# A change to a kernel

A Trainium2 kernel in Tile. Each change is traced through the code before it is run; then its result is given, and at the end why.

## The inputs

The reference program's inputs, by name, type and shape:

~~~text
x: float32 [1, 48, 48, 768]
L0_conv_qkv_w: float32 [768, 2304]
L0_conv_qkv_b: float32 [2304]
L0_conv_proj_w: float32 [768, 768]
L0_conv_proj_b: float32 [768]
L0_conv_rel_pos_h: float32 [95, 64]
L0_conv_rel_pos_w: float32 [95, 64]
L0_conv_ln1_g: float32 [768]
L0_conv_ln1_b: float32 [768]
L0_conv_ln2_g: float32 [768]
L0_conv_ln2_b: float32 [768]
L0_conv_mlp_w1: float32 [768, 3072]
L0_conv_mlp_b1: float32 [3072]
L0_conv_mlp_w2: float32 [3072, 768]
L0_conv_mlp_b2: float32 [768]
L1_conv_w1: float32 [2, 8, 96, 96]
L1_conv_b1: float32 [2, 8, 96]
L1_conv_w2: float32 [2, 8, 96, 96]
L1_conv_b2: float32 [2, 8, 96]
~~~

## The kernel

This version passes the check below. Parts that the changes do not touch are left out, as marked.

~~~python
from contextlib import ExitStack
from collections import deque
from functools import partial
import concourse.bass as bass
import concourse.tile as tile
from concourse import mybir
from concourse.bass import ds, ts
from concourse._compat import with_exitstack
F32 = mybir.dt.float32
F32R = mybir.dt.float32r
I32 = mybir.dt.int32
AF = mybir.ActivationFunctionType
# ... lines 13 to 16 left out
P = 128
HW = 48
T = HW * HW
NT = T // P
C = 768
NC = C // P
HD = 64
SG = 768
FF = 4 * C
# ... lines 26 to 29 left out
BS = C // NB
CH = C // 2
# ... lines 32 to 39 left out
def block_then_afno(
    ctx: ExitStack,
# ... lines 42 to 66 left out
):
# ... lines 68 to 73 left out
    const = ctx.enter_context(tc.tile_pool(name="const", bufs=1))
    ident = const.tile([P, P], F32, name="ident")
    vec = const.tile([P, V_N], F32, name="vec")
    eps = const.tile([P, 1], F32, name="eps")
    nc.vector.memset(eps, 1e-5)
# ... lines 79 to 82 left out
    dram = ctx.enter_context(tc.tile_pool(name="scratch", bufs=1, space=DRAM))
# ... lines 84 to 90 left out
    v_d = dram.tile([T, C], F32, name="v_d")
    oT = dram.tile([C, T], F32, name="oT")
    stat_d = [dram.tile([12, P], F32, name=f"stat_d{p}") for p in range(T // TB)]
    den_d = dram.tile([NC * (T // G), 2 * G], F32, name="den_d")
    big1 = ctx.enter_context(tc.tile_pool(name="big1", bufs=1))
    main = big1.tile([P, NT * C], F32, name="main")
    x1 = main.rearrange("p (t c) -> p t c", t=NT)
# ... lines 98 to 100 left out
    def normalise(pool, src, hat=None, made=None):
        stats = pool.tile([P, 2, 6], F32, name="stats")
        for i in range(2):
            nc.vector.bn_stats(stats[:, i, :], src[:, ts(i, C // 2)])
        mv = pool.tile([P, 2], F32, name="mv")
        nc.vector.bn_aggr(mv, stats.rearrange("p a b -> p (a b)"))
        rstd = pool.tile([P, 1], F32, name="rstd")
        nc.scalar.activation(rstd, mv[:, 1:2], AF.Sqrt, bias=eps)
        nc.vector.reciprocal(rstd, rstd)
        if hat is None:
            hat = pool.tile([P, C], F32, name="hat", bufs=4)
        last = nc.vector.tensor_scalar(hat, src, mv[:, 0:1], rstd, ALU.subtract, ALU.mult)
        if made is not None:
            made.append(last)
        return hat
    def transposed(psum, hats, dst, g, gcol, bcol, tag):
        for c in range(NC):
            tp = psum.tile([P, G], F32, name="tp", tag=tag)
            for i, hat in enumerate(hats):
                nc.tensor.transpose(tp[:, ts(i, P)], hat[:, ts(c, P)], ident)
            if c % 2:
                nc.scalar.activation(
                    dst[:, c, ts(g, G)], tp, AF.Identity, bias=col(bcol + c), scale=col(gcol + c)
                )
            else:
                nc.vector.tensor_scalar(
                    dst[:, c, ts(g, G)], tp, col(gcol + c), col(bcol + c), ALU.mult, ALU.add
                )
    def left(eng, a11, a12, a21, a22, s):
        eng.tensor_tensor(s[0], a21, a22, ALU.add)
        eng.tensor_tensor(s[1], s[0], a11, ALU.subtract)
        eng.tensor_tensor(s[2], a12, s[1], ALU.subtract)
        eng.tensor_tensor(a21, a11, a21, ALU.subtract)
    def right(eng, b11, b12, b21, b22, t):
        eng.tensor_tensor(t[0], b12, b11, ALU.subtract)
        eng.tensor_tensor(t[1], b22, t[0], ALU.subtract)
        eng.tensor_tensor(t[2], b21, t[1], ALU.subtract)
        eng.tensor_tensor(b12, b22, b12, ALU.subtract)
    def sums_of_tokens(xt, xs, piece=None):
# ... lines 140 to 142 left out
        for i, (dst, a, b) in enumerate(steps):
            if piece is None or piece == min(i, 2):
                nc.vector.tensor_tensor(dst, a, b, ALU.subtract)
    def parts_of_tokens(xt, xs, at=slice(None)):
# ... lines 147 to 152 left out
    with ExitStack() as flag_scope:
        flag_pool = flag_scope.enter_context(tc.tile_pool(name="flag", bufs=1))
# ... lines 155 to 161 left out
        with ExitStack() as att:
            cst = att.enter_context(tc.tile_pool(name="att_const", bufs=1))
            relT = cst.tile([P, 2, 2, 112], F32, name="relT")
            select = cst.tile([P, 2, P], F32R, name="select")
            r_pool = att.enter_context(tc.tile_pool(name="att_r", bufs=2))
            b_pool = att.enter_context(tc.tile_pool(name="att_b", bufs=3))
# ... lines 168 to 176 left out
            def two_parts(hi, lo, src):
# ... lines 178 to 184 left out
                nc.vector.tensor_tensor(lo, both, hi.bitcast(F32), ALU.subtract)
# ... lines 186 to 250 left out
            def constants(step):
# ... lines 252 to 257 left out
                else:
                    nc.vector.tensor_scalar(relT, relT, HD**0.5, None, ALU.mult)
                    nc.vector.tensor_copy(select, raw)
            def queries_keys_values(qkv):
# ... lines 262 to 276 left out
                wpool = qkv.enter_context(tc.tile_pool(name="qkv_w", bufs=1))
                stage = qkv.enter_context(tc.tile_pool(name="qkv_out", bufs=7))
                upool = qkv.enter_context(tc.tile_pool(name="qkv_u", bufs=2))
                ln1 = qkv.enter_context(tc.tile_pool(name="ln1", bufs=3))
                psum = qkv.enter_context(tc.tile_pool(name="ps_qkv", bufs=1, space=PSUM))
                small_banks(qkv.enter_context(tc.tile_pool(name="ps_q", bufs=1, space=PSUM)), 2)
                wv = wpool.tile([P, NC, C], F32, name="wv")
                wvs = wpool.tile([P, 3, 3, CH], F32, name="wvs")
                def weights_of_values(k):
                    nc.sync.dma_start(
                        out=wv[:, :, ts(k, CH)],
                        in_=qkv_w[:, ds(2 * C + k * CH, CH)].rearrange("(c p) f -> p c f", p=P),
# ... lines 289 to 295 left out
                def weights_of(pr, slot, behind=None):
                    w, ws = pairs[slot]
                    for i in range(2):
                        load = nc.sync.dma_start(
                            out=w[:, :, i],
                            in_=qkv_w[:, ds(i * C + pr * P, P)].rearrange("(c p) f -> p c f", p=P),
# ... lines 302 to 316 left out
                def arrive(g):
                    x3 = b_pool.tile([P, 3, C], F32, name="x3", tag="terms")
# ... lines 319 to 321 left out
                normalised = []
                def normal(t):
                    x3 = arrived[t // 3]
                    normalise(ln1, x3[:, t % 3], x3[:, t % 3], normalised)
                def gathered(p):
                    st = ln1.tile([P, 2, 6], F32, name="st", bufs=2)
                    nc.scalar.activation(st[:, 1], stats[p][:, 1], AF.Sqrt, bias=eps)
                    nc.vector.reciprocal(st[:, 1], st[:, 1])
                    nc.vector.tensor_copy(st[:, 0], stats[p][:, 0])
                    stats[p] = st
                def written(p):
                    bank = small_bank()
                    nc.tensor.transpose(
                        bank[:12, :P], stats[p].rearrange("p k t -> p (k t)"), ident
# ... lines 336 to 339 left out
                stats, spread = {}, {}
                def measured(t):
                    p, i = divmod(t, 6)
                    if i == 0:
                        stats[p] = ln1.tile([P, 2, 6], F32, name="stats_of", bufs=2)
                    src = arrived[t // 3][:, t % 3]
                    parts = ln1.tile([P, 2, 6], F32, name="stats")
                    for k in range(2):
                        nc.vector.bn_stats(parts[:, k, :], src[:, ts(k, C // 2)])
                    nc.vector.bn_aggr(stats[p][:, :, i], parts.rearrange("p a b -> p (a b)"))
# ... lines 350 to 363 left out
                def centred(p, c):
                    a = tokens[p][0][:, c]
                    nc.gpsimd.tensor_tensor(a, a, spread[p][:, 0], ALU.subtract)
                def scaled(p, c):
                    a = tokens[p][0][:, c]
                    nc.vector.scalar_tensor_tensor(
                        a, a, col(V_LN1G + c), spread[p][:, 1], ALU.mult, ALU.mult
                    )
                    nc.scalar.activation(a, a, AF.Identity, bias=col(V_LN1B + c))
                def token_sum(p, i):
# ... lines 374 to 379 left out
                    nc.vector.tensor_tensor(dst, a, b, ALU.subtract)
# ... lines 381 to 384 left out
                def channels_first(g):
                    xt, x3 = tokens[0][0], arrived[g]
                    for c0 in range(0, NC, 2):
# ... lines 388 to 393 left out
                        nc.vector.tensor_scalar(
                            xt[:, c0, ts(g % 2, G)], tp[0],
                            col(V_LN1G + c0), col(V_LN1B + c0), ALU.mult, ALU.add,
                        )
                        nc.scalar.activation(
                            xt[:, c0 + 1, ts(g % 2, G)], tp[1], AF.Identity,
                            bias=col(V_LN1B + c0 + 1), scale=col(V_LN1G + c0 + 1),
                        )
                def seven(product):
# ... lines 403 to 406 left out
                    m1 = upool.tile([P, G], F32, name="m1")
                    nc.scalar.copy(m1, made(0, 1, True))
                    u = upool.tile([P, G], F32, name="u")
                    nc.vector.tensor_tensor(u, made(1, 6, True), m1, ALU.add)
                    u7 = upool.tile([P, G], F32, name="u7")
                    nc.vector.tensor_tensor(u7, made(2, 7, True), u, ALU.add)
                    yield 2, 2, made(3, 5, True), u7
                    yield 1, 1, made(0, 2, False), None
                    yield 2, 1, made(2, 4, False), u
                    yield 1, 2, made(3, 3, False), u
                def queries_and_keys(p, pr, w, ws):
# ... lines 418 to 431 left out
                    for i, j, bank, other in seven(product):
                        bias = col((V_QB, V_KB)[i - 1] + pr)
                        o = stage.tile([P, G], F32, name="o")
                        if other is None:
                            nc.scalar.activation(o, bank, AF.Identity, bias=bias)
                        else:
                            nc.vector.scalar_tensor_tensor(o, bank, bias, other, ALU.add, ALU.add)
# ... lines 439 to 475 left out
                for p in range(T // TB):
                    work = [(0, pr) for pr in range(NC)] + [(1, i) for i in range(3)]
                    if p == 1:
                        work = work[NC:] + work[:NC]
                    elif p == 2:
                        work = work[:1] + work[NC:] + work[1:NC]
                    orders.append(work)
                pairs_left = [i for work in orders for kind, i in work if kind == 0]
                ahead = [weights_of(pairs_left.pop(0), i, normalised[2 + 2 * i]) for i in range(2)]
                slot = 0
                for p in range(T // TB):
# ... lines 487 to 490 left out
                    part_by_part = ExitStack()
                    part_by_part.enter_context(
                        tc.manual_schedule(
                            engines={
                                mybir.EngineType.DVE, mybir.EngineType.Activation,
                                mybir.EngineType.Pool,
# ... lines 497 to 499 left out
                    for n, (kind, i) in enumerate(orders[p]):
# ... lines 501 to 523 left out
                        if p < 2 and n in (2, 3):
                            for t in range(3):
                                measured(6 * (p + 1) + 3 * (n - 2) + t)
# ... lines 527 to 541 left out
                    part_by_part.close()
            with tc.manual_schedule(engines={mybir.EngineType.PE, mybir.EngineType.SP}):
                with ExitStack() as qkv:
                    queries_keys_values(qkv)
                psum = att.enter_context(tc.tile_pool(name="ps_att", bufs=1, space=PSUM))
                small_banks(psum, 1)
                kv_b = att.enter_context(tc.tile_pool(name="att_kv_b", bufs=1))
                o_pool = att.enter_context(tc.tile_pool(name="att_o", bufs=2))
# ... lines 550 to 602 left out
                def inverses(pr, c):
# ... lines 604 to 608 left out
                    nc.vector.reciprocal(rden, den[:ND, :32])
# ... lines 610 to 635 left out
                def scaled(keep):
                    while len(to_scale) > keep:
# ... lines 638 to 640 left out
                        nc.vector.tensor_tensor(
                            by_rows(o), by_blocks(ot), by_blocks(spread), ALU.mult
# ... lines 643 to 649 left out
                def between(pr, c, acc):
                    last = pr == NC - 1
                    work = {
# ... lines 653 to 656 left out
                    if last and c > 2:
                        work[5] += [partial(spread_out, 0), partial(scaled, 1), stored]
                    else:
                        work[5] += [partial(spread_out, 1), partial(scaled, 1)]
                    if c < 3:
                        work[0] = [partial(relative, pr, c + 3)]
                    elif not last and c < 5:
                        for n in range(3):
                            work.setdefault(n, []).append(partial(columns, pr + 1, 3 * (c - 3) + n))
                        if c == 4:
                            work[3] = [partial(relative, pr + 1, 0)]
                    elif not last:
                        work[0] = [partial(relative, pr + 1, 1)]
                        work[2] = [partial(relative, pr + 1, 2)]
                    if not last and c in (2, 3):
                        for n in range(3):
                            i = 3 * (c - 2) + n
                            work.setdefault(n + (1, 3)[c - 2], []).append(
                                partial(in_columns, pr + 1, i)
                            )
                    return work
                with tc.manual_schedule(
                    engines={mybir.EngineType.Activation, mybir.EngineType.DVE}
                ):
                    for pr in range(NC):
                        for c in range(T // G):
# ... lines 683 to 701 left out
                            work = between(pr, c, acc)
                            for i in range(6):
                                for what in work.get(i, ()):
# ... lines 705 to 709 left out
        ln2 = flag_scope.enter_context(tc.tile_pool(name="ln2", bufs=4))
        for i in range(4):
            ln2.tile([P, C], F32, name="hat")
        pj = flag_scope.enter_context(tc.tile_pool(name="proj", bufs=2))
        pws = pj.tile([P, 3, 3, CH], F32, name="pws", bufs=1)
        def residual(t):
            nc.sync.dma_start(out=x1[:, t, :], in_=x[ts(t, P), :])
            nc.gpsimd.tensor_tensor(x1[:, t, :], x1[:, t, :], pb, ALU.add)
# ... lines 718 to 727 left out
        def sum_of_weights(i):
            a11, a12, a21, a22 = weight_parts()
            s1, s2, s4 = (pws[:, i] for i in range(3))
            dst, a, b, op = (
                (s1, a21, a22, ALU.add), (s2, s1, a11, ALU.subtract),
                (s4, a12, s2, ALU.subtract), (a21, a11, a21, ALU.subtract),
# ... lines 734 to 740 left out
        def plainly(psum, u, og, after=None):
            for j in range(2):
                for k in range(2):
# ... lines 744 to 748 left out
                    half = x1[:, 2 * u + j, ts(k, CH)]
# ... lines 750 to 753 left out
        def projected(psum, pool, u, og, sums):
# ... lines 755 to 771 left out
            def half(j, k):
                return x1[:, 2 * u + j, ts(k, CH)]
# ... lines 774 to 790 left out
        EARLY, PAIRS = 4, NT // 2
        kept = {}
        with tc.tile_pool(name="ps_flag", bufs=1, space=PSUM) as psum, tc.tile_pool(
            name="ps_early", bufs=1, space=PSUM
        ) as psum_early, tc.tile_pool(name="proj_early", bufs=2) as pe, tc.manual_schedule(
            engines={
                mybir.EngineType.PE, mybir.EngineType.SP, mybir.EngineType.DVE,
                mybir.EngineType.Activation, mybir.EngineType.Pool,
            }
        ):
            og = {0: outputs(0, pj)}
            pb = pj.tile([P, C], F32, name="pb", bufs=1)
# ... lines 803 to 806 left out
            b2 = pj.tile([P, C], F32, name="b2_early", bufs=1)
# ... lines 808 to 814 left out
            nc.vector.tensor_tensor(both, within[:, 0:1], within[:, 1:2], ALU.mult)
# ... lines 816 to 829 left out
            line = psum.tile([1, P], F32, name="line")
# ... lines 831 to 847 left out
        with tc.If(safe < 1):
            with ExitStack() as att:
                xnT = main.rearrange("p (c t) -> p c t", c=NC)
                with tc.tile_pool(name="g_ln1", bufs=3) as ln1, tc.tile_pool(
                    name="g_ps_ln1", bufs=2, space=PSUM
                ) as psum:
                    for g in range(T // G):
                        hats = []
                        for i in range(3):
                            xi = ln1.tile([P, C], F32, name="g_xt")
                            nc.sync.dma_start(out=xi, in_=x[ts(3 * g + i, P), :])
                            hats.append(normalise(ln1, xi))
                        transposed(psum, hats, xnT, g, V_LN1G, V_LN1B, tag="m")
                psum = att.enter_context(tc.tile_pool(name="ps_gen", bufs=2, space=PSUM))
                cst = att.enter_context(tc.tile_pool(name="gen_const", bufs=1))
                w_pool = att.enter_context(tc.tile_pool(name="gen_w", bufs=1))
                q_pool = att.enter_context(tc.tile_pool(name="gen_q", bufs=1))
                p_pool = att.enter_context(tc.tile_pool(name="gen_p", bufs=2))
                s_pool = att.enter_context(tc.tile_pool(name="gen_s", bufs=2))
# ... lines 867 to 869 left out
                nc.vector.tensor_scalar(kb, vec[:, V_KB : V_KB + NC], HD**-0.5, None, ALU.mult)
# ... lines 871 to 873 left out
                for pr in range(NC):
                    w3 = []
                    for n, name in enumerate(("g_wq", "g_wk", "g_wv")):
                        w = w_pool.tile([P, NC, P], F32, name=name)
                        nc.sync.dma_start(
                            out=w,
                            in_=qkv_w[:, ds(n * C + pr * P, P)].rearrange("(c p) f -> p c f", p=P),
# ... lines 881 to 885 left out
                    for g in range(T // G):
# ... lines 887 to 891 left out
                        nc.scalar.activation(
                            k_aug[0][0:64, ts(g, G)], kp[0:64, :], AF.Identity,
                            bias=kb[0:64, pr : pr + 1], scale=HD**-0.5,
                        )
                        nc.vector.tensor_scalar(
                            k_aug[1][0:64, ts(g, G)], kp[64:128, :], HD**-0.5, kb[64:128, pr : pr + 1],
                            ALU.mult, ALU.add,
# ... lines 899 to 911 left out
                    for sg in range(T // SG):
# ... lines 913 to 916 left out
                        for i in range(2):
# ... lines 918 to 923 left out
                            nc.scalar.activation(
                                q_aug[0][0:64, ts(i, G)], qp[0:64, :], AF.Identity,
                                bias=vec[0:64, V_QB + pr : V_QB + pr + 1],
# ... lines 927 to 965 left out
                        for j in range(2):
                            for qt in range(SG // P):
# ... lines 968 to 986 left out
                                nc.scalar.activation(s, s, AF.Exp, bias=nmx, accum_out=den)
                                rden = s_pool.tile([P, 1], F32, name="rden")
                                nc.vector.reciprocal(rden, den)
                                diag = s_pool.tile([P, P], F32, name="diag")
                                nc.gpsimd.tensor_scalar(diag, ident, rden, None, ALU.mult)
# ... lines 992 to 1010 left out
                                nc.vector.tensor_tensor(ot[rows, :], op[rows, :], bc[rows, :], ALU.mult)
# ... lines 1012 to 1015 left out
            with tc.tile_pool(name="g_ps_proj", bufs=2, space=PSUM) as psum, tc.tile_pool(
# ... lines 1017 to 1027 left out
        in_order = ExitStack()
        in_order.enter_context(
            tc.manual_schedule(
                engines={mybir.EngineType.PE, mybir.EngineType.Pool, mybir.EngineType.SP}
            )
        )
        with tc.tile_pool(name="ps_proj", bufs=1, space=PSUM) as psum, tc.tile_pool(
            name="ps_turn", bufs=2, space=PSUM
        ) as psum_turn, tc.tile_pool(name="proj_late", bufs=2) as pl:
            hats, ogs = [], {EARLY: sums_of_outputs(pl, kept[EARLY])}
            for u in range(EARLY, PAIRS):
# ... lines 1039 to 1044 left out
                if n in (2, 3):
                    transposed(
                        psum_turn, hats[3 * (n - 2) :][:3], xt, n - 2, V_LN2G, V_LN2B, tag="t"
# ... lines 1048 to 1050 left out
                if n < 3:
                    for t in (2 * n, 2 * n + 1):
                        hats.append(normalise(ln2, x1[:, t, :]))
                        nc.gpsimd.tensor_tensor(x1[:, t, :], x1[:, t, :], b2, ALU.add)
    turn = ctx.enter_context(tc.tile_pool(name="turn", bufs=6))
    first_loads = []
    def load_frequencies(part, k0):
        block, n = PARTS[part]
        k, c = divmod(block * BS, CH)
        rows = z1[k].rearrange("(r k) c -> r k c", k=32)
        tiles = []
        for k in range(k0, min(k0 + 4, KW), 2):
            nk = min(2, KW - k)
            zi = turn.tile([P, C], F32, name="zi", tag="turn")
            zi = zi[: 2 * HW, : 2 * n * BS].rearrange("p (k c) -> p k c", k=2)
            nc.sync.dma_start(out=zi[:, :nk], in_=rows[:, k : k + nk, ds(c, n * BS)])
            tiles.append(zi)
        return tiles
    with ExitStack() as mlp:
        bias = mlp.enter_context(tc.tile_pool(name="mlp_const", bufs=1))
        b2 = bias.tile([P, C], F32, name="b2")
        rows_dft = bias.tile([P, 3, 8, 64], F32, name="rows_dft")
        psum = mlp.enter_context(tc.tile_pool(name="ps_mlp", bufs=1, space=PSUM))
        hpool = mlp.enter_context(tc.tile_pool(name="mlp_h", bufs=2))
        upool = mlp.enter_context(tc.tile_pool(name="mlp_u", bufs=2))
        apart = mlp.enter_context(tc.tile_pool(name="apart", bufs=1))
        apart.tile([P, 560], F32, name="apart")
        wpool = mlp.enter_context(tc.tile_pool(name="mlp_w", bufs=2))
        n_f = FF // FCH
        kept = {}
        ready_w = {}
        def weights(p, n):
            w = wpool.tile([P, NC, FCH], F32, name="w1")
            nc.sync.dma_start(
                out=w, in_=mlp_w1[:, ts(n, FCH)].rearrange("(c p) f -> p c f", p=P)
            )
            ws = wpool.tile([P, 3, 3, P], F32, name="w1s")
            a11, a12, a21, a22 = (w[:, ds(3 * j, 3), ts(i, P)] for i in range(2) for j in range(2))
            left(nc.gpsimd, a11, a12, a21, a22, [ws[:, i] for i in range(3)])
            v = wpool.tile([P, 2, C], F32, name="w2")
            nc.sync.dma_start(
                out=v, in_=mlp_w2[ts(n, FCH), :].rearrange("(j p) c -> p j c", p=P)
            )
            vs = wpool.tile([P, 3, CH], F32, name="w2s")
            right(
                nc.gpsimd, v[:, 0, :CH], v[:, 0, CH:], v[:, 1, :CH], v[:, 1, CH:],
                [vs[:, i] for i in range(3)],
            )
            ready_w[p, n] = a11, a12, a21, a22, ws, v, vs
        def hidden(p, n):
            a11, a12, a21, a22, ws, v, vs = ready_w.pop((p, n))
            h = hpool.tile([P, 2, TB], F32, name="hT")
            hs = hpool.tile([P, 3, G], F32, name="hs", bufs=1)
            kept[p, n] = h, hs, v, vs
            bank = [psum.tile([P, G], F32, name=f"h{i}") for i in range(4)]
            def product(i, a, b, start):
                for c in range(3):
                    nc.tensor.matmul(
                        bank[i], a[:, c, :], b[:, c, :],
                        start=(start and c == 0), stop=(c == 2), skip_group_check=not start,
                    )
            def gelu(i, k, src):
                nc.scalar.activation(
                    h[:, i, ts(k, G)], src, AF.Gelu, bias=col(V_B1 + 2 * n + i)
                )
            def summed(src, other, name, bufs=2):
                t = upool.tile([P, G], F32, name=name, bufs=bufs)
                nc.vector.tensor_tensor(t, src, other, ALU.add)
                return t
            b11, b21, t3, b22, t1, t2, t4 = parts_of_tokens(xt, xs)
            s1, s2, s4 = (ws[:, i] for i in range(3))
            product(0, a11, b11, True)
            m1 = upool.tile([P, G], F32, name="m1")
            nc.scalar.copy(m1, bank[0])
            product(1, s2, t2, True)
            u = summed(bank[1], m1, "u")
            yield
            product(2, a21, t3, True)
            u7 = summed(bank[2], u, "u7")
            product(3, s1, t1, True)
            gelu(1, 1, summed(bank[3], u7, "c", 3))
            yield
            product(0, a12, b21, False)
            gelu(0, 0, bank[0])
            product(2, a22, t4, False)
            gelu(1, 0, summed(bank[2], u, "c", 3))
            product(3, s4, b22, False)
            gelu(0, 1, summed(bank[3], u, "c", 3))
            left(
                nc.vector, h[:, 0, :G], h[:, 1, :G], h[:, 0, G:], h[:, 1, G:],
                [hs[:, i] for i in range(3)],
            )
            yield
        acc = {}
        def added(p, n, i):
            h, hs, v, vs = kept[p, n]
            bank = [psum.tile([P, CH], F32, name=f"o{k}") for k in range(4)]
            if n == 0:
                acc[i] = upool.tile([P, CH], F32, name=f"acc{i}", bufs=1)
            a11, a12, s3, a22 = (
                h[:, f, ds(k * G + i * P, P)] for f, k in ((0, 0), (1, 0), (0, 1), (1, 1))
            )
            s1, s2, s4 = (hs[:, k, ts(i, P)] for k in range(3))
            b11, t3, b21, b22 = (v[:, f, ts(k, CH)] for f in range(2) for k in range(2))
            t1, t2, t4 = (vs[:, k] for k in range(3))
            t = 2 * (p * 3) + i
            x11, x12, x21, x22 = (
                x1[:, t + 3 * j, ts(k, CH)] for j in range(2) for k in range(2)
            )
            def product(k, a, b, start, *into):
                nc.tensor.matmul(bank[k], a, b, start=start, stop=True, skip_group_check=not start)
                for dst in into:
                    nc.vector.tensor_tensor(dst, bank[k], dst, ALU.add)
            nc.tensor.matmul(bank[0], a11, b11, start=True, stop=True)
            if n == 0:
                nc.vector.tensor_copy(acc[i], bank[0])
            else:
                nc.vector.tensor_tensor(acc[i], bank[0], acc[i], ALU.add)
            product(1, s2, t2, True, acc[i])
            product(2, s3, t3, True, x22)
            product(3, s1, t1, True, x22)
            product(0, a12, b21, False, x11)
            product(2, a22, t4, False, x21)
            product(3, s4, b22, False, x12)
            if n == n_f - 1:
                nc.vector.tensor_tensor(x21, x21, acc[i], ALU.add)
                nc.gpsimd.tensor_tensor(x12, x12, acc[i], ALU.add)
                nc.gpsimd.tensor_tensor(x22, x22, acc[i], ALU.add)
        def rows_forward(p):
            for k in range(2):
                for g in (2 * p, 2 * p + 1):
                    zp = []
                    for pair in (((0, 0), (0, 1)), ((0, 2), (1, 3)), ((1, 2), (1, 5)),
                                 ((1, 4), (2, 5)), ((2, 6), (2, 7))):
                        for i, r in pair:
                            if r // 2 == len(zp):
                                zp.append(psum.tile([P, CH], F32, name="zp", tag=f"o{len(zp)}"))
                            nc.tensor.matmul(
                                zp[r // 2][ts(r % 2, 64)], rows_dft[:, i, r],
                                x1[:, 3 * g + i, ts(k, CH)],
                                start=((i, r) not in ((1, 2), (2, 5))),
                                stop=((i, r) not in ((0, 2), (1, 5))), skip_group_check=True,
                            )
                    zt4 = turn.tile([P, 4, CH], F32, name="zt", bufs=2)
                    for a in range(4):
                        zt = zt4[:, a]
                        if p < 2:
                            nc.scalar.copy(zt, zp[a])
                        else:
                            balanced_copy(a, zt, zp[a])
                        nc.sync.dma_start(out=z1[k][ts(4 * g + a, P), :], in_=zt)
# ... lines 1202 to 1211 stand in the diff
                j, c = divmod(i, NC)
                tp = psum.tile([P, G], F32, name="tp2", tag=f"h{i % 4}")
                for k in range(3):
                    nc.tensor.transpose(tp[:, ts(k, P)], hats[3 * j + k][:, ts(c, P)], ident)
                nc.scalar.activation(
# ... lines 1217 to 1222 stand in the diff
                    nc.sync.dma_start(out=b2, in_=mlp_b2[0, :].partition_broadcast(P))
                    nc.sync.dma_start(out=rows_dft, in_=c_rows)
                work = hidden(p, n)
                for i in range(3):
                    next(work)
                    if n:
# ... lines 1229 to 1236 stand in the diff
                added(p, n_f - 1, i)
            if p < 2:
                sums_of_tokens(xt, xs)
# ... lines 1240 to 1245 stand in the diff
        cst = sp.enter_context(tc.tile_pool(name="spec_const", bufs=1))
        zin = sp.enter_context(tc.tile_pool(name="spec_in", bufs=2))
        mid = sp.enter_context(tc.tile_pool(name="spec_mid", bufs=2))
        size = 0
        def view(rows, *shape):
            nonlocal size
            n = 1
            for k in shape:
                n *= k
            size += n
            names = "abc"[: len(shape)]
            dims = dict(zip(names, shape))
            return shared[:rows, ds(size - n, n)].rearrange(
                f"p ({' '.join(names)}) -> p {' '.join(names)}", **dims
            )
        a1 = view(BS, 2, NB, BS)
        a2 = view(BS, NB, 2, BS)
        d2 = view(2 * HW, NB, BS)
        a1d = view(BS, NB, BS)
        a1e = view(BS, NB, BS)
        irows = view(4 * KW, 6, P)
        icols = view(2 * HW, 2 * HW)
        cols = view(2 * HW, 2 * HW)
        d1 = cst.tile([BS, 2, NB], F32, name="d1")
        nc.sync.dma_start(out=cols, in_=c_cols)
        nc.sync.dma_start(out=a1, in_=fw1)
        nc.sync.dma_start(out=d1, in_=fb1)
        nc.sync.dma_start(out=a2, in_=fw2)
        for t in range(2):
            nc.sync.dma_start(
                out=d2[ts(t, HW)].rearrange("p n o -> p (n o)"),
                in_=fb2[t, :].partition_broadcast(HW),
            )
        nc.sync.dma_start(out=icols, in_=c_icols)
        nc.sync.dma_start(out=irows, in_=c_irows)
        nc.vector.tensor_tensor(a1d, a1[:, 1], a1[:, 0], ALU.subtract)
        nc.vector.tensor_scalar(a1e, a1[:, 1], -1.0, None, ALU.mult)
        nc.vector.tensor_tensor(a1e, a1e, a1[:, 0], ALU.subtract)
        z2_h = [z.rearrange("(r k) c -> r k c", k=KW) for z in z2]
        NBH = PARTS[0][1]
        def by_k(a):
            return a.rearrange("p (k h) -> p k h", h=HW)
        class Unit:
            def __init__(self, part, k0):
                self.part, self.k0 = part, k0
                self.block, self.nb = PARTS[part]
                self.nk = min(4, KW - k0)
                self.n = self.nk * HW
                self.zz = []
            def load(self):
                self.zi = first_loads.pop(0) if first_loads else load_frequencies(self.part, self.k0)
            def columns(self, i):
                if i == 0:
                    self.xf = mid.tile([BS, NBH, 2, 4, HW], F32, name="xf")
                if i >= self.nk:
                    return
                fp = psum.tile([BS, NBH, 2, HW], F32, name="fp", tag="f")
                for b in range(self.nb):
                    nc.tensor.matmul(
                        fp[:, b].rearrange("p t h -> p (t h)"), self.zi[i // 2][:, i % 2, ts(b, BS)], cols,
                        start=True, stop=True,
                    )
                balanced_copy(i, self.xf[:, : self.nb, :, i, :], fp[:, : self.nb])
            def first(self, i):
                if i == 0:
                    self.o1 = mid.tile([BS, NBH, 4, 3, HW], F32, name="o1")
                if i >= self.nb:
                    return
                b = self.block + i
                re, im = (
                    self.xf[:, i, t, : self.nk, :].rearrange("p k h -> p (k h)") for t in range(2)
                )
                both = mid.tile([BS, 4 * HW], F32, name="both", bufs=3)
                nc.vector.tensor_tensor(both[:, : self.n], re, im, ALU.add)
                l1 = psum.tile([BS, 4 * HW], F32, name="l1", tag="l1", bufs=1)
                lp = psum.tile([BS, 2, 4 * HW], F32, name="lp", tag="l")
                nc.tensor.matmul(lp[:, 0, : self.n], a1e[:, b], im, start=True, stop=True)
                nc.tensor.matmul(lp[:, 1, : self.n], a1d[:, b], re, start=True, stop=True)
                nc.tensor.matmul(
                    l1[:, : self.n], a1[:, 0, b], both[:, : self.n], start=True, stop=True
# ... lines 1326 to 1333 left out
                for t in range(2):
                    nc.scalar.activation(
                        self.o1[:, i, : self.nk, 1 + t], by_k(pre[:, t, : self.n]), AF.Relu,
                        bias=d1[:, t, b : b + 1],
                    )
                nc.gpsimd.tensor_scalar(
                    self.o1[:, i, : self.nk, 0], self.o1[:, i, : self.nk, 2], -1.0, None, ALU.mult
                )
            def second(self, i):
# ... lines 1343 to 1357 left out
                nc.gpsimd.tensor_tensor(flat, flat, cl, ALU.subtract)
# ... lines 1359 to 1394 left out
        def rows_back(part, g):
# ... lines 1396 to 1400 left out
            ):
# ... lines 1402 to 1414 left out
                y1 = x1[:, 3 * g + i, at]
                nc.vector.tensor_tensor(y1, rp[i], y1, ALU.add)
                if i == 2 or (part, g) == (len(PARTS) - 1, 5):
                    t0 = 0 if (part, g) != (len(PARTS) - 1, 5) else i
                    nc.sync.dma_start(
# ... lines 1420 to 1422 left out
                        in_=x1[:, 3 * g + t0 : 3 * g + i + 1, at],
                    )
                yield
# ... lines 1426 to 1439 left out
        for i in range(3):
            at_round(len(units) + 1, i, next, thirds)
        with tc.manual_schedule(engines={mybir.EngineType.PE}):
# ... lines 1443 to 1504 left out
def _laid_out(x, given):
# ... lines 1506 to 1526 left out
    arrays = {
        "x": np.asarray(x).reshape(T, C),
        "x_blocks": np.asarray(x).reshape(6, 8, 3, 16, C).transpose(0, 2, 1, 3, 4).reshape(T, C),
        "x_turned": np.asarray(x).reshape(6, 8, 3, 16, C).transpose(4, 0, 2, 1, 3).reshape(C, T),
# ... lines 1531 to 1535 left out
        "v_b": w["L0_conv_qkv_b"][None, 2 * C :],
# ... lines 1537 to 1545 left out
def kernel(x, **given):
# ... lines 1547 to 1561 left out
    args.append(nc.dram_tensor("out_0_dram", (T, C), F32, kind="ExternalOutput").ap())
# ... lines 1563 to 1565 left out
    return r.results[0]["out_0_dram"].reshape(1, HW, HW, C)
~~~

## The check

Each version is built for the chip and then run in the instruction-level simulator with its race detector on. The run must end, and the outputs must be finite and agree with the reference within bounds. A version can fail by a data race, a semaphore race, a deadlock, NaN or inf, wrong values, a read of memory that it has not written, or a refusal by the build. The simulator fills memory that was never written with NaN and refuses most reads of bytes that still belong to an earlier tile. Tile gives a tile its slot at its first write; tiles of one tag take their slots in the order in which the code first writes them, while other ready work may be reordered; a deadlock over slots is found when the kernel is built.

## Change 1, to the kernel above

~~~diff
--- before.py
+++ after.py
@@ -1202,10 +1202,29 @@
                 if (p, k) == (2, 0):
                     first_loads.extend(load_frequencies(0, k0) for k0 in (0, 4))
         hats = {}
+        measures = {}
+        def measured(p, i):
+            if i == 0:
+                measures[p] = [
+                    upool.tile([P, 6, 2], F32, name="mv6", bufs=1),
+                    upool.tile([P, 6], F32, name="rstd6", bufs=1),
+                ]
+            stats = upool.tile([P, 2, 6], F32, name="stats")
+            for k in range(2):
+                nc.vector.bn_stats(stats[:, k, :], x1[:, 6 * p + i, ts(k, C // 2)])
+            nc.vector.bn_aggr(measures[p][0][:, i], stats.rearrange("p a b -> p (a b)"))
+            if i == 5:
+                mv, rstd = measures[p]
+                nc.scalar.activation(rstd, mv[:, :, 1], AF.Sqrt, bias=eps)
         def normalised(p, i):
             t = 6 * p + i
+            mv, rstd = measures[p]
+            if i == 0:
+                nc.vector.reciprocal(rstd, rstd)
             hats[i] = turn.tile([P, C], F32, name="hat2", tag="turn")
-            normalise(upool, x1[:, t, :], hats[i])
+            nc.vector.tensor_scalar(
+                hats[i], x1[:, t, :], mv[:, i, 0:1], rstd[:, i : i + 1], ALU.subtract, ALU.mult
+            )
             nc.gpsimd.tensor_tensor(x1[:, t, :], x1[:, t, :], b2, ALU.add)
         def turned(piece):
             for i in range(4 * piece, 4 * piece + 4):
@@ -1217,6 +1236,10 @@
                     xt[:, c, ts(j, G)], tp, AF.Identity, bias=col(V_LN2B + c), scale=col(V_LN2G + c)
                 )
         weights(0, 0)
+        part_by_part = ExitStack()
+        part_by_part.enter_context(
+            tc.manual_schedule(engines={mybir.EngineType.DVE, mybir.EngineType.Activation})
+        )
         for p in range(T // TB):
             for n in range(n_f):
                 if (p, n) == (0, 2):
@@ -1229,8 +1252,11 @@
                         added(p, n - 1, i)
                 if n < n_f - 1 and (p == 0 or n):
                     weights(p, n + 1)
-                if p < 2 and 4 <= n < 10:
-                    normalised(p + 1, n - 4)
+                if p < 2 and 3 <= n < 9:
+                    measured(p + 1, n - 3)
+                if p < 2 and n > 8:
+                    for i in range(2 * (n - 9), 2 * (n - 8)):
+                        normalised(p + 1, i)
             for i in range(3):
                 if p < 2:
                     turned(i)
@@ -1240,6 +1266,7 @@
                 for n in range(2):
                     weights(p + 1, n)
             rows_forward(p)
+        part_by_part.close()
         in_order.close()
     with ExitStack() as sp:
         psum = sp.enter_context(tc.tile_pool(name="ps_spec", bufs=2, space=PSUM))
~~~

### Trace

1. Diff in order.
 - Hunk 1a adds `measures` and `measured(p, i)`. They use new `upool` tags `mv6` [P,6,2] and `rstd6` [P,6], both bufs=1, plus `stats`. They read `x1[:, 6*p+i]` and run one Sqrt when i is 5.
 - Hunk 1b: `normalised` runs the reciprocal at i=0, then writes the `turn` tile from `mv` and `rstd` slices. The Pool add of `b2` stays.
 - Hunk 2 opens `tc.manual_schedule` for DVE and Activation around the whole p loop.
 - Hunk 3 calls `measured` for n 3..8 and `normalised` for n above 8.
 - Hunk 4 closes the stack before `in_order.close()`.

2. Trip counts. In `weights`, `w` is cut as `ts(i, P)` for i in 0..1 and `w2` as `(j p)` with j of 2, so FCH is 256 and n_f = 3072/256 = 12. `measured(p+1, n-3)` for n=3..8 gives i=0..5. `range(2*(n-9), 2*(n-8))` gives 0,1 at n=9, then 2,3 at n=10 and 4,5 at n=11. Every token tile is measured once and normalised once, in order, and all measurement ends at n=8, before n=9.

3. Are the statistics whole before they are read? `bn_aggr` writes `mv6[:, i]`, two contiguous values, for each of six i. The Sqrt reads `mv[:, :, 1]`, six variances at step 2, after i=5, and fills all of `rstd6` with `bias=eps`. The reciprocal in place follows once, at i=0, and then come the reads `rstd[:, i : i + 1]` and `mv[:, i, 0:1]`. All are fp32 SBUF operands, and both pointer scalars share a dtype, as the Trainium skill's page on DVE scalar operands requires. Each byte has a writer; this closes.

4. Does anything change x1 between measuring and normalising? `added(p, ...)` writes tokens 6p+i and 6p+i+3, that is 6p..6p+5, and `rows_forward(p)` reads the same range. `measured(p+1, ...)` reads 6p+6..6p+11, whose only writer in this loop is the `b2` add in `normalised`, which comes after that tile's `tensor_scalar`. The values agree with the old ones.

5. Slots of the new tags. `mv6` for p=2 is first written in trip p=1, n=3; the p=1 tile was last read at p=0, n=11. `rstd6` behaves alike. `turn` has six buffers: hats 0..5 are made at n=9..11 and read by `turned` after the n loop, before the next set. Space: two-buffer `mv` and `rstd` tags give way to one-buffer tags of 48 and 24 bytes, so there is no growth.

6. Now hunk 2: DVE and Activation become program-ordered, joining PE, Pool and SP from `in_order`. With every queue in program order, a hang over a slot needs a tile whose first write comes, in code order, before or with the last use of the tile whose slot it takes. Question: does any tag in the loop do this? The candidates are the tags with few buffers.

7. `hT` has two buffers. `hidden(p, n)` writes it first at `gelu(1, 1, ...)` in its second stage; the slot's former tile is n-2, finished by `added(p, n-2, 2)` in the trip before. Closed. The banks `h0..h3` and `o0..o3` have one buffer each: the next tile of `o` is written by the next `added` or by `rows_forward`, after the evacuating DVE adds or copies of the previous one have been issued in code order. Closed. `m1`, `u` and `u7` live and die within one `hidden`.

8. `hs = hpool.tile([P, 3, G], F32, name="hs", bufs=1)`. Its first write is `left(nc.vector, ...)`, which stands after the second `yield`, hence in the third `next(work)`. The loop is `for i in range(3): next(work)`, `if n:`, `added(p, n - 1, i)`. Take p=0, n=1. The code order is:
 - i=0: first stage, then `added(0, 0, 0)`.
 - i=1: second stage, then `added(0, 0, 1)`.
 - i=2: third stage, which includes `left` writing hs(1), then `added(0, 0, 2)`.
 The last call reads `s1, s2, s4 = (hs[:, k, ts(2, P)] ...)` of hs(0), in `product(1, s2, ...)`, `product(3, s1, ...)` and `product(3, s4, b22, False, x12)`. So hs(1) is first written before hs(0) is last read, and there is one slot.

9. What does that first write wait for? `eng.tensor_tensor(s[0], a21, a22, ALU.add)` needs the slot, which frees only after the matmuls of `added(0, 0, 2)` that read hs(0). Could PE finish those while DVE stands at `left`? On PE, `matmul(bank[0], a11, b11)` can go. Later comes `product(0, a12, b21, False, x11)`, which accumulates into bank[0], and this must follow the DVE read `tensor_copy(acc[i], bank[0])`. That copy belongs to `added(0, 0, 2)`, so it is behind `left` on the DVE queue. Likewise `product(3, s4, b22, False, x12)` must follow the DVE add of bank[3] into x22, also behind `left`.

10. The cycle: DVE `left` waits for the hs slot; the slot waits for the s4 matmul; that matmul waits for DVE reads of `o0` and `o3`; those reads sit behind `left` in DVE's fixed order. Before the change DVE was not in a manual schedule here, so ready adds of `added` could pass the blocked `left`. PE never needed hs inside `hidden`, which kept it live. Does n=0 escape? Yes: with n=0 no `added` runs, and hs(0) takes a free slot. From n=1 the cycle is unconditional.

11. Remaining places. `part_by_part` closes before `in_order`, so the contexts nest. In `rows_forward` the copies follow their matmuls, and `zt` with two buffers is stored by SP in code order. Sqrt between Gelus costs table loads only.

12. Weighing: the statistics, indices and space all hold. The one fault is the single `hs` slot under a program-ordered DVE, and it is met at p=0, n=1 on every schedule the new context permits. The forecast is a deadlock over a slot, to be found when the kernel is built. What remains open is only whether the manual schedule pins order strictly.

Verdict before the run: it deadlocks (chance of passing: 6 in 100).

### Result

The version deadlocked.

~~~text
DeadlockException: Deadlock detected!
Tile w2_35452 (needed by I-35453, InstDMACopy from kernel.py::1091) is waiting for a slot of tag 'w2' (without tag= or offset=, a tile's tag is its name) of pool 'mlp_w' (bufs=2); all of that tag's slots are held by w2_35271, w2_35334.
Tile hs_35342 (needed by I-35422, InstTensorTensor from kernel.py::130) is waiting for a slot of tag 'hs' (without tag= or offset=, a tile's tag is its name) of pool 'mlp_h' (bufs=1); all of that tag's slots are held by hs_35281.
If the tiles on a line above must be live at the same time, raise bufs= for their tag or give some of them another tag.
  line 1590, in kernel: with _tile.TileContext(nc) as tc:
~~~

## Trying a fix

Steps 8 to 10 found this fault: `hs_35342` is hs(1), its waiting I-35422 is the first write in `left`, and `hs_35281` is hs(0). The `w2_35452` line follows from it: `added(0, 0, 2)`, still blocked, also reads `w2_35271`.

~~~diff
--- before.py
+++ after.py
@@ -1137,4 +1137,5 @@
             product(3, s4, b22, False)
             gelu(0, 1, summed(bank[3], u, "c", 3))
+            yield
             left(
                 nc.vector, h[:, 0, :G], h[:, 1, :G], h[:, 0, G:], h[:, 1, G:],
@@ -1251,4 +1252,5 @@
                     if n:
                         added(p, n - 1, i)
+                next(work)
                 if n < n_f - 1 and (p == 0 or n):
                     weights(p, n + 1)
~~~

`left` becomes a fourth stage, issued after `added(p, n - 1, 2)`, so the old `hs` has had its last read before the new first write in code order. Four `yield` lines match four `next(work)` calls. `hs` and the changed `h` are read only by `added(p, n, ...)`, which comes later. No space is added, unlike a second `hs` buffer of 3 * G floats. The remaining risk is a slot or order fault in left-out lines. Chance of passing: 87 in 100.

The patched version passed the check.

The run confirms the patch for the check; the patched version was not run on a chip. It cures the fault without another buffer. It gives up having `left` ahead of the last `added` of the trip in DVE's order. The forecast's "read only by `added(p, n, ...)`" is false: `left` itself reads `s[0]`, `s[1]` and parts of `h`, which does no harm. No other printed place needs mending.

## Why change 1 failed

The rule comes from the check's text: a tile takes its slot at its first write, so with `bufs=1` the old tile's last read must be able to finish before the new tile's first write. Under a fixed program order that read may not wait for anything behind that write on the same engine.

Before the change DVE was outside `in_order`, so ready evacuations could pass the blocked `left`.

On a chip. The build stops while the instructions are being ordered, so no program exists and nothing reaches a chip.

The trace in hindsight. The forecast was right, and by the true cause. Steps 8 and 9 decided it.

Step 4 is false in "whose only writer in this loop is the `b2` add": `added(p+1, ...)` also writes tokens 6p+6 to 6p+11, with t = 6(p+1)+i and t+3 for i 0..2. It does so in trip p+1, after those tiles have been normalised, so the step's conclusion stands.

The doubt left in step 12, whether the manual schedule pins order strictly, is settled by the deadlock. The `w2` wait was not foreseen. No second fault was named, and the patched version showed none.

To carry over. When a change puts one more engine under a fixed program order, check each tile whose first write precedes in code order the last use of the tile whose slot it takes, whatever the number of slots. Then ask whether that last use waits, directly or through other engines, for work that a fixed order keeps behind that first write.
